# A change to a kernel

A Trainium2 kernel in raw Bass. Each change is traced through the code before it is run; then its result is given, and at the end why.

## The inputs

From the reference program:

~~~python
kernel_name = 'mk_lm_tower_d1_tok_ids2048_r4_ed7b90'
~~~

The reference program's inputs, by name, type and shape:

~~~text
x: int32 [2, 1024]
L0_tok_emb: float32 [12500, 75]
L0_tok_W: float32 [75, 512]
L0_tok_b: float32 [512]
L0_attn_W_qkv: float32 [1536, 512]
L0_attn_b_qkv: float32 [1536]
L0_attn_W_out: float32 [512, 512]
L0_attn_b_out: float32 [512]
L0_ffn_W1: float32 [7, 512, 512]
L0_ffn_Wg: float32 [7, 512, 512]
L0_ffn_W2: float32 [7, 512, 512]
L0_ffn_Ws1: float32 [512, 512]
L0_ffn_Wsg: float32 [512, 512]
L0_ffn_Ws2: float32 [512, 512]
L0_ffn_gate_w: float32 [512, 7]
L0_ffn_gate_b: float32 [7]
L0_ffn_biases: float32 [7]
~~~

## The kernel

This version passes the check below. Parts that the changes do not touch are left out, as marked.

~~~python
import collections
from contextlib import ExitStack
import concourse.bass as bass
from concourse import mybir
ALU = mybir.AluOpType
ACT = mybir.ActivationFunctionType
AXX = mybir.AxisListType.X
F32 = mybir.dt.float32
F32R = mybir.dt.float32r
BF16 = mybir.dt.bfloat16
I32 = mybir.dt.int32
P = 128
BATCH, SEQ = 2, 1024
TOKENS = BATCH * SEQ
TILES = TOKENS // P
TPB = SEQ // P
D = 512
DC = D // P
EMB = 75
EMBX = EMB + 2
HEADS, DK = 16, 32
# ... lines 22 to 25 left out
EXPERTS, TOPK = 7, 3
HID = 512
SLOTS = TOKENS * TOPK // P + EXPERTS - 1
# ... lines 29 to 33 left out
def products(pe, out, terms, before=None):
    last = None
    for i, (l, r) in enumerate(terms):
        if before:
            before(i)
        last = pe.matmul(out, l, r, start=(i == 0), stop=(i == len(terms) - 1))
    return last
def phase_a(nc, t, keep):
    ident, rt, rs, wq, wr, w2 = (keep[n] for n in ("ident", "rt", "rs", "wq", "wr", "w2"))
    with ExitStack() as ctx:
        sb = lambda n, s, d: ctx.enter_context(nc.sbuf_tensor("a_" + n, s, d))
        sem = lambda n: ctx.enter_context(nc.semaphore("a_" + n))
# ... lines 46 to 54 left out
        room = keep["q"][:, :, :].rearrange("p t d -> p (t d)")
# ... lines 56 to 61 left out
        ids = sb("ids", [P, TILES], I32)
        rows = sb("rows", [P, TILES, EMBX], F32)
        rsc = sb("rsc", [P, TILES, EMBX], F32)
        wch = sb("wch", [EMBX, 2, D], F32R)
        wct = sb("wct", [P, 2, DC, EMBX], F32R)
        scale = sb("scale", [EMBX, 1], F32)
# ... lines 68 to 72 left out
        ss = sb("ss", [P, TILES], F32)
        var = sb("var", [P, TILES], F32)
        rstd = sb("rstd", [P, TILES], F32)
        nhalf = sb("nhalf", [P, QT], F32)
        tok_in = sem("tok_in")
        w_in = [sem(f"w_in{c}") for c in range(DC)]
# ... lines 79 to 108 left out
        with nc.Block() as block:
            @block.sync
            def _(sp):
# ... lines 112 to 114 left out
                for c in range(DC):
# ... lines 116 to 124 left out
                const["end"](sp)
                sp.wait_ge(keep["out_w_in"], 16)
            @block.gpsimd
            def _(pool):
                pool.memset(rows[:, :, :], 1.0).then_inc(const_set, 1)
                pool.wait_ge(const_set, 1)
                pool.wait_ge(ids_in, 16)
                def gather(n):
                    pool.indirect_dma_start(out=rows[:, n, 0:EMB], out_offset=None, in_=t["emb"],
                                            in_offset=bass.IndirectOffsetOnAxis(ap=ids[:, n:n + 1], axis=0)
# ... lines 135 to 143 left out
                pool.affine_select(out=scale[:, :], in_=root[:, :], compare_op=ALU.not_equal, fill=1.0,
# ... lines 145 to 147 left out
                for n in range(QT, TILES):
                    gather(n)
                def root_of(g):
                    at = slice(g * QT, (g + 1) * QT)
                    pool.wait_ge(sq_ok, (g + 1) * QT)
                    pool.tensor_scalar(var[:, at], ss[:, at], 1.0 / D, LN_EPS, ALU.mult, ALU.add).then_inc(var_ok, 1)
# ... lines 154 to 157 left out
                for r in range(2):
                    for j in range(2):
                        pool.wait_ge((wqh_ok, wql_ok)[r], j + 1)
                        src = wq[:, r, j * D:(j + 1) * D].bitcast(F32).rearrange("p (a d) -> p a d", d=DK)
                        dst = wr[:, r, j * D:(j + 1) * D].rearrange("p (a d) -> p a d", d=DK)
                        for k in range(2):
                            pool.tensor_copy(dst[:, :, k * HF:(k + 1) * HF], src[:, :, (1 - k) * HF:(2 - k) * HF]
# ... lines 165 to 168 left out
            def _(pe):
# ... lines 170 to 172 left out
                def turn(kind, g):
                    k = turn_no(kind, g)
                    bank_free(k)
                    if kind == "w":
                        pe.wait_ge(wc_ok, 1)
                        for c in range(DC):
                            mm = pe.transpose(pt[k % 2][:, c * P:c * P + EMB + 1], wc[0:EMB + 1, c * P:(c + 1) * P],
                                              ident[0:EMB + 1, 0:EMB + 1])
                    else:
# ... lines 182 to 185 left out
                        src = rows if kind == "r" else rsc
                        for i in range(QT):
                            mm = pe.transpose(pt[k % 2][0:EMBX, i * P:(i + 1) * P], src[:, g * QT + i, :], ident[:, :])
                    mm.then_inc(pt_ps, 1)
                def embed(n):
# ... lines 191 to 198 left out
                    products(pe, ph[n % 2][:, :],
# ... lines 200 to 240 left out
            def _(act):
                def high(kind, g):
                    k = turn_no(kind, g)
                    act.wait_ge(pt_ps, k + 1)
                    if kind == "w":
                        act.wait_ge(const_set, 6)
                        act.activation(wct[:, 0, :, 0:EMB + 1],
                                       pt[k % 2][:, :].rearrange("p (c n) -> p c n", c=DC)[:, :, 0:EMB + 1], ACT.Copy
                                       ).then_inc(pth_ok, 1)
                    else:
                        act.activation((rt if kind == "r" else rs)[:, 0, g * GN:(g + 1) * GN], pt[k % 2][0:EMBX, :],
                                       ACT.Copy).then_inc(pth_ok, 1)
                def weight(c):
                    act.wait_ge(w_in[c], 16)
                    act.activation(wh[:, c, :], stage[:, c, :], ACT.Copy).then_inc(wh_ok, 1)
# ... lines 256 to 262 left out
                act.activation(w2[:, 0, :], wt, ACT.Copy).then_inc(w2h_ok, 1)
                act.wait_ge(wc_ok, 1)
                act.activation(wch[0:EMB + 1, 0, :], wc[0:EMB + 1, :], ACT.Copy).then_inc(wch_ok, 1)
# ... lines 266 to 275 left out
                act.activation(brh, brow, ACT.Copy).then_inc(brh_ok, 1)
# ... lines 277 to 283 left out
                for j in range(3):
                    act.wait_ge(fold, j + 1)
                    act.activation(wq[:, 0, j * D:(j + 1) * D], pw[j][0:EMBX, :], ACT.Copy).then_inc(wqh_ok, 1)
# ... lines 287 to 291 left out
            def _(dve):
                def low(kind, g):
                    k = turn_no(kind, g)
                    dve.wait_ge(pth_ok, k + 1)
                    if kind == "w":
                        dve.tensor_tensor(wct[:, 1, :, 0:EMB + 1],
                                          pt[k % 2][:, :].rearrange("p (c n) -> p c n", c=DC)[:, :, 0:EMB + 1],
                                          wct[:, 0, :, 0:EMB + 1].bitcast(F32), ALU.subtract).then_inc(ptl_ok, 1)
                    else:
                        dst = rt if kind == "r" else rs
                        at = slice(g * GN, (g + 1) * GN)
                        dve.tensor_tensor(dst[:, 1, at], pt[k % 2][0:EMBX, :], dst[:, 0, at].bitcast(F32),
                                          ALU.subtract).then_inc(ptl_ok, 1)
                def weight(c):
                    dve.wait_ge(wh_ok, c + 1)
                    dve.tensor_tensor(wl[:, c, :], stage[:, c, :], wh[:, c, :].bitcast(F32), ALU.subtract
                                      ).then_inc(wl_ok, 1)
                def scaled(g):
# ... lines 310 to 312 left out
                    dve.tensor_tensor(rsc[:, at, 0:EMB + 1], rows[:, at, 0:EMB + 1],
# ... lines 314 to 318 left out
                dve.tensor_scalar(wt, tw, scale[:, 0:1], None, ALU.mult).then_inc(wt_ok, 1)
                dve.wait_ge(wt_ok, 1)
                dve.tensor_reduce(total[0:E1, :], wt[0:E1, :], AXX, ALU.add).then_inc(wt_ok, 1)
# ... lines 322 to 324 left out
                dve.tensor_scalar(wc[0:E1, :], wt[0:E1, :], mean[0:E1, 0:1], None, ALU.subtract).then_inc(wc_ok, 1)
                dve.wait_ge(w2h_ok, 1)
                dve.tensor_tensor(w2[:, 1, :], wt, w2[:, 0, :].bitcast(F32), ALU.subtract).then_inc(w2_ok, 1)
                dve.wait_ge(wch_ok, 1)
                dve.wait_ge(wc_ok, 1)
                dve.tensor_tensor(wch[0:E1, 1, :], wc[0:E1, :], wch[0:E1, 0, :].bitcast(F32), ALU.subtract
# ... lines 331 to 337 left out
                dve.tensor_tensor(brl, brow, brh.bitcast(F32), ALU.subtract).then_inc(brl_ok, 1)
# ... lines 339 to 345 left out
                for j in range(3):
                    dve.wait_ge(wqh_ok, j + 1)
                    dve.tensor_tensor(wq[:, 1, j * D:(j + 1) * D], pw[j][0:EMBX, :],
                                      wq[:, 0, j * D:(j + 1) * D].bitcast(F32), ALU.subtract).then_inc(wql_ok, 1)
# ... lines 350 to 357 left out
def phase_b(nc, t, keep):
    vo, ident, identb, cs = keep["q"], keep["ident"], keep["identb"], keep["cs"]
    rs, wq, wr, q3t, k3t = keep["rs"], keep["wq"], keep["wr"], keep["q3t"], keep["k3t"]
    with ExitStack() as ctx:
        sb = lambda n, s, d: ctx.enter_context(nc.sbuf_tensor("b_" + n, s, d))
        sem = lambda n: ctx.enter_context(nc.semaphore("b_" + n))
        bank = lambda n: ctx.enter_context(nc.psum_tensor("b_" + n, [P, QB], F32))
        ST, RING = 2, 4
# ... lines 366 to 423 left out
        def spread(n, own, start, end):
            cost = [0.25 + width(piece) / QB for piece in own]
            return [(start + (end - start) * sum(cost[:i]) / sum(cost), ("score", n, piece))
                    for i, piece in enumerate(own)]
        def beside(n):
            out = spread(n, scores_of(0, 0), 0.02, 0.30) + [(0.36, ("maxima", n, 0))]
            if n + 1 == UNITS:
                return sorted(out + [(0.1 + 0.2 * c, ("out_w", n, c)) for c in range(DC)], key=lambda step: step[0])
# ... lines 432 to 437 left out
        def opening():
            value = iter(range(TILES))
# ... lines 440 to 480 left out
        for at in plan:
# ... lines 482 to 486 left out
        def ring_bank(at, i=0):
# ... lines 488 to 498 left out
        keep["out_wh"] = [q3t[:, 0, 0, c, :] for c in range(DC)]
        keep["out_wl"] = [q3t[:, 0, 1, c, :] for c in range(DC)]
        with nc.Block() as block:
            @block.sync
            def _(sp):
                def stack(n, b, p):
                    j, k = halves[p]
                    def send(src, row):
                        rows = slice(row * DK, (row + 1) * DK)
                        for h in range(HPG):
                            dst = q3t[rows, b, k, h, :] if j == 0 else k3t[rows, b, h, k * QB:(k + 1) * QB]
                            sp.dma_start(dst.bitcast(F32), src[h * DK:(h + 1) * DK, p % 2, :].bitcast(F32)
# ... lines 511 to 531 left out
            def _(pool):
                pool.memset(ones[:, :], 1.0).then_inc(set_, 1)
                pool.nop().then_inc(norm, 1)
                def step(kind, what, n, b, g):
                    if kind == "proj":
                        p, u = what, what % 2
                        pool.wait_ge(rotated, 2 * place[kind, n, p])
                        pool.tensor_tensor(rc[:, u, :], rc[:, u, :], rn[:, u, :], ALU.add).then_inc(roped, 1)
                    elif kind == "split":
# ... lines 541 to 545 left out
                        pool.tensor_tensor(lo[:, u, :], rc[:, u, :], hi[:, u, :].bitcast(F32), ALU.subtract
# ... lines 547 to 557 left out
            def _(pe):
                pe.nop().then_inc(pv, NB)
                def free(at, i=0):
# ... lines 561 to 563 left out
                    last, part = users[u - RING]
                    if last[0] == "proj":
                        pe.wait_ge(rotated, 2 * (place[last] - 1) + part + 1)
                    elif last[0] == "score":
                        pe.wait_ge(mx_ok, place[last])
                    else:
                        pe.wait_ge(mxt_ok, place[last])
                def project(n, b, g, p):
# ... lines 572 to 574 left out
                    for i, w in enumerate((wq, wr)):
                        free(("proj", n, p), i)
                        products(pe, ring_bank(("proj", n, p), i)[:, :],
                                 [(w[:, 0, cols], rs[:, 0, at]), (w[:, 0, cols], rs[:, 1, at]),
                                  (w[:, 1, cols], rs[:, 0, at])]).then_inc(turned, 1)
                def value(m):
# ... lines 581 to 584 left out
                    products(pe, acc[m % 2][:, :], [(rs[:, 0, at], wq[:, 0, cols]), (rs[:, 0, at], wq[:, 1, cols]),
# ... lines 586 to 624 left out
                def weigh(n, b, g, i, which):
                    (Q, kt), off = blocks[i], offset(i)
                    if which == 0:
                        if n == 0 and i == 0:
                            pe.wait_ge(v_ok, TILES)
# ... lines 630 to 654 left out
            def _(act):
                act.nop().then_inc(ex, ST)
                act.nop().then_inc(pv_out, 1)
                def step(kind, what, n, b, g):
                    if kind == "split":
# ... lines 660 to 664 left out
                        act.activation(hi[:, u, :], rc[:, u, :], ACT.Copy).then_inc(hi_ok, 1)
                    elif kind == "top":
# ... lines 667 to 669 left out
                        act.activation(dst, rc[h * DK:(h + 1) * DK, p % 2, :], ACT.Copy).then_inc(top_ok, 1)
                    elif kind == "value":
                        act.wait_ge(v_ps, what + 1)
                        act.activation(vo[:, what, :], acc[what % 2][:, :], ACT.Copy).then_inc(v_ok, 1)
                    elif kind == "maxima":
# ... lines 675 to 678 left out
                        act.activation(mxt[:, Q, :], ring_bank((kind, n, Q))[0:HPG * SPB, 0:P], ACT.Copy, scale=-1.0
                                       ).then_inc(mxt_ok, 1)
                    elif kind == "score_t":
# ... lines 682 to 686 left out
                        act.activation(e[:, j % (2 * HPG), 0:w], sc_t[j % ST][:, 0:w], ACT.Exp, scale=SCALE
                                       ).then_inc(ex, 1)
                    elif kind == "out_w":
                        act.wait_ge(keep["out_w_in"], 16)
                        act.activation(keep["out_wh"][what], keep["out_w"][:, what, :], ACT.Copy).then_inc(owh_ok, 1)
                    elif kind == "sum" and ends(what):
# ... lines 693 to 695 left out
                        act.activation(pvs[:, :], acc[0][:, :], ACT.Copy).then_inc(pv_out, 1)
                units(step)
            @block.vector
            def _(dve):
                dve.nop().then_inc(sum_out, 1)
                dve.nop().then_inc(rec_ok, RECS)
                def step(kind, what, n, b, g):
# ... lines 703 to 726 left out
                    elif kind == "out_w":
                        dve.wait_ge(owh_ok, what + 1)
                        dve.tensor_tensor(keep["out_wl"][what], keep["out_w"][:, what, :],
                                          keep["out_wh"][what].bitcast(F32), ALU.subtract).then_inc(owl_ok, 1)
# ... lines 731 to 742 left out
                dve.wait_ge(owl_ok, DC)
MATS = 3
class Weights:
    def __init__(self, nc, ctx, t):
        self.t = t
        self.W = ctx.enter_context(nc.sbuf_tensor("W", [P, 2, MATS, 2, DC, HID], F32R))
        self.stage = ctx.enter_context(nc.sbuf_tensor("stage", [P, MATS, DC * HID], F32))
        self.landed = [ctx.enter_context(nc.semaphore(f"w_landed{m}")) for m in range(MATS)]
        self.w_hi = ctx.enter_context(nc.semaphore("w_hi"))
        self.w_lo = ctx.enter_context(nc.semaphore("w_lo"))
    def part(self, l, m, part):
        return self.W[:, bass.ds(l % 2, 1), m, part, :, :].rearrange("p a c n -> p (a c n)")
# ... lines 755 to 763 stand in the diff
    def split_high(self, act, l, m):
        act.wait_ge(self.landed[m], l * 16 + 16)
        act.activation(self.part(l, m, 0), self.stage[:, m, :], ACT.Copy).then_inc(self.w_hi, 1)
    def split_low(self, dve, l, m):
        dve.wait_ge(self.w_hi, l * MATS + m + 1)
        dve.tensor_tensor(self.part(l, m, 1), self.stage[:, m, :], self.part(l, m, 0).bitcast(F32),
                          ALU.subtract).then_inc(self.w_lo, 1)
    def wait(self, pe, l, m):
        pe.wait_ge(self.w_lo, l * MATS + m + 1)
def phase_c(nc, t, keep, logits, weights):
    heads, ident, rt, w2 = keep["q"], keep["ident"], keep["rt"], keep["w2"]
    wh, wl = keep["out_wh"], keep["out_wl"]
    with ExitStack() as ctx:
        sb = lambda n, s, d: ctx.enter_context(nc.sbuf_tensor("c_" + n, s, d))
        sem = lambda n: ctx.enter_context(nc.semaphore("c_" + n))
        banks = lambda n, k: [ctx.enter_context(nc.psum_tensor(f"c_{n}{u}", [P, D], F32)) for u in range(k)]
        OB = 3
        ps_o, ps_x, ps_g = banks("ps_o", OB), banks("ps_x", 2), banks("ps_g", 2)
        gw = sb("gw", [P, DC, EXPERTS], F32)
        gb = sb("gb", [P, EXPERTS], F32)
        ah = sb("ah", [P, 2, D], F32R)
# ... lines 785 to 791 stand in the diff
        nhalf = sb("nhalf", [P, 1], F32)
        FIRST_SPLIT = 10
        held = sem("held")
        const_in = sem("const_in")
        const_set = sem("const_set")
        ah_ok = sem("ah_ok")
        al_ok = sem("al_ok")
        proj = sem("proj")
# ... lines 800 to 808 left out
        xt_ok = sem("xt_ok")
        gate = sem("gate")
        gate_ok = sem("gate_ok")
        def steps(*stages):
            for n in range(-3, TILES + 1):
                for f, lead in stages:
                    if 0 <= n + lead < TILES:
                        f(n + lead, (n + lead) % 2)
        with nc.Block() as block:
            @block.sync
            def _(sp):
                sp.dma_start(gw[:, :, :], t["gate_w"].rearrange("(c p) e -> p c e", p=P)).then_inc(const_in, 16)
# ... lines 821 to 825 left out
                def store_x(m, u):
                    sp.wait_ge(xn_ok, m + 1)
                    sp.dma_start(t["xn"][m * P:(m + 1) * P, :], xn[:, u, :]).then_inc(x_out[u], 16)
                steps((store_h, 1), (store_x, 0))
                for u in range(2):
                    sp.wait_ge(h_out[u], 8 * TILES)
                    sp.wait_ge(x_out[u], 8 * TILES)
# ... lines 833 to 841 left out
            def _(pe):
                def project(m, u):
# ... lines 844 to 847 left out
                    parts += [(a[:, u, c * P:(c + 1) * P], w[c])
                              for c in range(DC) for a, w in ((ah, wh), (ah, wl), (al, wh))]
                    products(pe, ps_o[m % OB][:, :], parts,
                             lambda i: pe.wait_ge(al_ok, m + 1) if i == 3 else None).then_inc(proj, 1)
                def turn(m, u):
                    pe.wait_ge(xn_ok, m + 1)
                    if m >= 2:
                        pe.wait_ge(xt_ok, m - 1)
                    for c in range(DC):
                        mm = pe.transpose(ps_x[u][:, c * P:(c + 1) * P], xn[:, u, c * P:(c + 1) * P], ident[:, :])
                    mm.then_inc(xt_ps, 1)
                def weigh(m, u):
                    pe.wait_ge(const_in, 32)
# ... lines 861 to 867 stand in the diff
            def _(act):
                def high(m, u):
                    if m >= 2:
                        act.wait_ge(proj, m - 1)
                    act.activation(ah[:, u, :], heads[:, m, :], ACT.Copy).then_inc(ah_ok, 1)
                def residual(m, u):
                    act.wait_ge(proj, m + 1)
                    if m >= 2:
                        act.wait_ge(h_out[u], (m // 2) * 16)
                        act.wait_ge(xn_ok, m - 1)
# ... lines 878 to 886 stand in the diff
                steps((high, 3), (residual, 1), (out, 0), (split, 0))
            @block.vector
            def _(dve):
                def low(m, u):
                    dve.wait_ge(ah_ok, m + 1)
                    dve.tensor_tensor(al[:, u, :], heads[:, m, :], ah[:, u, :].bitcast(F32), ALU.subtract
                                      ).then_inc(al_ok, 1)
                def measure(m, u):
# ... lines 895 to 897 left out
                    dve.nop().then_inc(held, 1)
# ... lines 899 to 902 left out
                    dve.tensor_scalar(mv[:, u, 1:2], mv[:, u, 1:2], LN_EPS, None, ALU.add).then_inc(var_ok, 1)
                def normalise(m, u):
# ... lines 905 to 908 left out
                    dve.tensor_scalar(xn[:, u, :], h[:, u, :], mv[:, u, 0:1], rstd[:, u, 0:1],
                                      ALU.subtract, ALU.mult).then_inc(xn_ok, 1)
                def logit(m, u):
                    dve.wait_ge(const_in, 32)
                    dve.wait_ge(gate, m + 1)
                    dve.tensor_tensor(logits[:, m, :], ps_g[u][:, 0:EXPERTS], gb[:, :], ALU.add).then_inc(gate_ok, 1)
                def split(m, u):
                    if 0 <= m - FIRST_SPLIT < MATS:
                        weights.split_low(dve, 0, m - FIRST_SPLIT)
                steps((low, 3), (normalise, 0), (measure, 1), (logit, -1), (split, 0))
                dve.wait_ge(gate_ok, TILES)
def routing(nc, ctx, t, logits, plan):
    E, T = EXPERTS, TILES
    PAD = 8
    sb = lambda n, s, d=F32: ctx.enter_context(nc.sbuf_tensor("r_" + n, s, d))
    sem = lambda n: ctx.enter_context(nc.semaphore("r_" + n))
# ... lines 925 to 928 left out
    before = sb("before", [P, P], BF16)
    ones_b = sb("ones_b", [P, P], BF16)
    marks = sb("marks", [P, T])
    slot_no = sb("slot_no", [P, SLOTS])
# ... lines 933 to 947 left out
    sp_ = sb("sp", [P, T, E])
# ... lines 949 to 966 left out
    at = sb("at", [P, SLOTS, E])
    at2 = sb("at2", [P, SLOTS, E])
    run1 = sb("run1", [P, SLOTS])
    isf = sb("isf", [P, SLOTS])
    later = sb("later", [P, SLOTS])
# ... lines 972 to 977 left out
    count = [0]
    def step(dve, ins):
        count[0] += 1
        ins.then_inc(c, 1)
        dve.wait_ge(c, count[0])
# ... lines 983 to 988 left out
    def constants(pool):
# ... lines 990 to 1001 left out
        pool.iota(slot_no[:, :], pattern=[[1, SLOTS]], base=0, channel_multiplier=0,
# ... lines 1003 to 1017 left out
    def select(dve):
# ... lines 1019 to 1022 left out
        step(dve, TT(lc[:, :, :], logits[:, :, :], te(m1[:, :]), ALU.subtract))
        dve.wait_ge(exp_ok, 1)
        step(dve, RED(s1[:, :], ex[:, :, :], AXX, ALU.add))
        step(dve, dve.reciprocal(r1[:, :], s1[:, :]))
        step(dve, TT(pr[:, :, :], ex[:, :, :], te(r1[:, :]), ALU.mult))
        step(dve, TT(bp[:, :, :], pr[:, :, :], over_t(bb[:, :]), ALU.add))
# ... lines 1029 to 1035 left out
        step(dve, TT(gts[:, :, :], gt[:, :, :], eqt[:, :, :], ALU.add))
        step(dve, RED(rank[:, :, :], pair(gts), AXX, ALU.add))
        step(dve, TS(sel[:, :, :], rank[:, :, :], TOPK - 0.5, None, ALU.is_lt))
        step(dve, dve.tensor_copy(selb[:, :, :], sel[:, :, :]))
        assert count[0] == SELECTED
    def rows(dve):
        TT, TS, RED = dve.tensor_tensor, dve.tensor_scalar, dve.tensor_reduce
        step(dve, TT(sp_[:, :, :], sel[:, :, :], pr[:, :, :], ALU.mult))
        step(dve, RED(s2[:, :], sp_[:, :, :], AXX, ALU.add))
# ... lines 1045 to 1048 left out
        for i in range(4):
            sh = 1 << i
            step(dve, TT(cum[:, i + 1, PAD:, :], cum[:, i, PAD:, :], cum[:, i, PAD - sh:PAD + T - sh, :], ALU.add))
# ... lines 1052 to 1054 left out
        step(dve, RED(nt[:, :], cnt[:, :, :], AXX, ALU.add))
        step(dve, TT(ntt[:, :, :], nt[:, :].unsqueeze(1).broadcast_to([P, E, E]), tri[:, :, :], ALU.mult))
        step(dve, RED(base[:, :], ntt[:, :, :], AXX, ALU.add))
        step(dve, TS(base128[:, :], base[:, :], float(P), None, ALU.mult))
        step(dve, TT(off[:, :, :], cum[:, 4, PAD:, :], cum[:, 0, PAD:, :], ALU.subtract))
        step(dve, TT(off2[:, :, :], ps[:, 0, 0:T * E].rearrange("p (t e) -> p t e", e=E), off[:, :, :], ALU.add))
        step(dve, TT(pos[:, :, :], off2[:, :, :], over_t(base128[:, :]), ALU.add))
    def place(dve):
        TT, TS, RED = dve.tensor_tensor, dve.tensor_scalar, dve.tensor_reduce
        for k in range(TOPK):
            step(dve, TS(is_k[:, k, :, :], rank[:, :, :], float(k), None, ALU.is_equal))
            step(dve, TT(pos_k[:, k, :, :], is_k[:, k, :, :], pos[:, :, :], ALU.mult))
            step(dve, RED(plan["row"][:, k, :], pos_k[:, k, :, :], AXX, ALU.add))
            step(dve, TT(w_k[:, k, :, :], is_k[:, k, :, :], w[:, :, :], ALU.mult))
            step(dve, RED(plan["pair"][:, k, :, 1:2].bitcast(F32).rearrange("p t o -> p (t o)"),
                     w_k[:, k, :, :], AXX, ALU.add))
        assert count[0] == PLACED
    def by_slot(a):
        return a.unsqueeze(2).broadcast_to([P, SLOTS, E])
    def by_expert(a):
        return a.unsqueeze(1).broadcast_to([P, SLOTS, E])
    def pick(dve, slot_value, expert_value, op, weight, out):
        step(dve, dve.tensor_tensor(at[:, :, :], by_slot(slot_value), by_expert(expert_value), op))
        step(dve, dve.tensor_tensor(at2[:, :, :], at[:, :, :], by_expert(weight), ALU.mult))
        step(dve, dve.tensor_reduce(out, at2[:, :, :], AXX, ALU.add))
    def runs(dve):
# ... lines 1081 to 1083 left out
        step(dve, RED(run_of[:, :], sot[:, :, :], AXX, ALU.add))
# ... lines 1085 to 1087 left out
    def loads(dve):
        TT, TS, RED = dve.tensor_tensor, dve.tensor_scalar, dve.tensor_reduce
        step(dve, TS(later[:, :], run1[:, :], 1.0, None, ALU.add))
        pick(dve, later[:, :], run_of[:, :], ALU.is_equal, num_some[:, :], plan["next"][:, :])
        step(dve, dve.tensor_copy(plan["load"][:, :], isf[:, :]))
        step(dve, TS(plan["run"][:, :], run1[:, :], -1.0, None, ALU.add))
        for r in range(2):
            step(dve, TS(s1[:, 0:E], run_of[:, :], float(r), None, ALU.is_equal))
            step(dve, TT(s2[:, 0:E], s1[:, 0:E], num_some[:, :], ALU.mult))
            step(dve, RED(plan["first"][:, r:r + 1], s2[:, 0:E], AXX, ALU.add))
        assert count[0] == ROUTED
    return {"load": load, "constants": constants, "exponentials": exponentials, "prefixes": prefixes,
            "dve": (select, rows, place, runs, loads), "steps": c, "constants_ok": pset}
SELECTED, PLACED, ROUTED = 13, 45, 67
class Step:
    def __init__(self, n, at, r, routed):
        self.n, self.at, self.r, self.u, self.routed = n, at, r % 4, r % 2, routed
        self.known = isinstance(n, int)
        self.first = self.known and n == 0
    @staticmethod
    def of(n):
        return Step(n, n - TILES if n >= TILES else n, n, n >= TILES)
    def near(self, k):
        if self.known:
            return Step.of(self.n + k) if self.n + k < TILES + SLOTS else None
        return Step(self.n + k, self.at + k, self.r + k, self.routed)
    def uses(self, size):
        return (self.at - self.r % size) // size + 1
def experts(nc, t, keep, logits, plan, weights):
    ident = keep["ident"]
    N = TILES + SLOTS
    assert TILES % 4 == 0 and D == HID
    with ExitStack() as ctx:
        sb = lambda n, s, d: ctx.enter_context(nc.sbuf_tensor("e_" + n, s, d))
# ... lines 1122 to 1128 stand in the diff
        hl = sb("hl", [P, HID], F32R)
        pairs = sb("pairs", [P, 4, 2], I32)
# ... lines 1131 to 1137 stand in the diff
        xl_ok = sem("xl_ok")
        g_ps = sem("g_ps")
        u_ps = sem("u_ps")
        sg_ok = sem("sg_ok")
        hs_ok = sem("hs_ok")
        h_ps = sem("h_ps")
        hh_ok = sem("hh_ok")
        hl_ok = sem("hl_ok")
        y_ps = sem("y_ps")
        y_ok = sem("y_ok")
        held = sem("held")
        added = sem("added")
        y_free = sem("y_free")
        idx_ok = sem("idx_ok")
        sent = [[sem(f"sent{u}{k}") for k in range(TOPK)] for u in range(2)]
# ... lines 1153 to 1168 stand in the diff
            return eng.value_load(plan[tab][0:1, bass.ds(slot, 1)], min_val=lo, max_val=hi)
        def run_of(eng, a):
            return value(eng, "run", a.at, 0, EXPERTS - 1)
        with nc.allow_low_precision(reason="whole numbers, written as int32"), nc.Block() as block:
            @block.sync
            def _(sp):
                def load_pairs(a):
                    sp.dma_start(pairs[:, a.r, :], t["table"][bass.ds(a.at * P, P), :]).then_inc(pair_in[a.r], 16)
# ... lines 1177 to 1183 stand in the diff
                            for u in range(2):
# ... lines 1185 to 1196 stand in the diff
                    elif a.routed:
                        with sp.If(value(sp, "load", a.at, 0, 1) > 0):
                            weights.load(sp, run_of(sp, a) + 3, value(sp, "next", a.at, 0, EXPERTS - 1))
                        sp.nop()
                steps(sp, body)
                runs = run_of(sp, Step.of(N - 1))
                for m in range(MATS):
                    sp.wait_ge(weights.landed[m], runs * 16 + 64)
                    sp.nop().then_inc(held, 1)
            @block.gpsimd
            def _(pool):
                def gather(a):
                    pool.wait_ge(pair_in[a.r], a.uses(4) * 16)
                    pool.nop().then_inc(held, 1)
                    pool.indirect_dma_start(out=x[:, a.u, :], out_offset=None, in_=t["xn"],
                                            in_offset=bass.IndirectOffsetOnAxis(ap=pairs[:, a.r, 0:1], axis=0)
# ... lines 1213 to 1230 stand in the diff
                            pool.wait_ge(sent[u][k], (tile - u) // 2 * 16)
                    pool.tensor_copy(idx[:, u, :], plan["row"][:, :, bass.ds(tile, 1)].rearrange("p k a -> p (k a)")
                                     ).then_inc(idx_ok, 1)
                    pool.tensor_copy(sent_pair[:, u, :, 0:1], plan["pair"][:, :, bass.ds(tile, 1), 0:1]
                                     .rearrange("p k a w -> p k (a w)")).then_inc(idx_ok, 1)
                    pool.tensor_copy(sent_pair[:, u, :, 1:2].bitcast(F32),
                                     plan["pair"][:, :, bass.ds(tile, 1), 1:2].bitcast(F32)
                                     .rearrange("p k a w -> p k (a w)")).then_inc(idx_ok, 1)
                    pool.wait_ge(idx_ok, tile * 3 + 3)
                    pool.nop().then_inc(held, 1)
                    for k in range(TOPK):
# ... lines 1242 to 1255 stand in the diff
                    if not a.routed and (not a.known or SEND <= a.n < SEND + TILES // 2):
                        for u in range(2):
# ... lines 1258 to 1270 stand in the diff
                def three(out, ah, al, l, m):
                    return products(pe, out, [(a[:, c * P:(c + 1) * P], weights.chunk(l, m, part, c))
                                              for c in range(DC) for a, part in ((ah, 0), (ah, 1), (al, 0))])
                def load_of(a):
                    return run_of(pe, a) + 1 if a.routed else 0
                def down(a):
                    l = load_of(a)
                    weights.wait(pe, l, 2)
                    pe.wait_ge(hl_ok, a.n + 1)
# ... lines 1280 to 1286 stand in the diff
                    pe.wait_ge(xl_ok, a.n + 1)
                    if not a.first:
                        pe.wait_ge(sg_ok, a.n)
                    three(ps_g[:, :], xh[:, a.u, :], xl[:, a.u, :], l, 0).then_inc(g_ps, 1)
                    weights.wait(pe, l, 1)
# ... lines 1292 to 1298 stand in the diff
                    pe.wait_ge(hs_ok, a.n + 1)
                    if not a.first:
                        pe.wait_ge(hl_ok, a.n)
                    for c in range(DC):
                        mm = pe.transpose(ps_h[:, c * P:(c + 1) * P], hs[:, c * P:(c + 1) * P], ident[:, :])
                    mm.then_inc(h_ps, 1)
                    if a.known and a.n == 2:
                        route["prefixes"](pe)
                steps(pe, body)
# ... lines 1308 to 1327 stand in the diff
                            weights.split_high(act, 2, m)
                    elif a.routed:
                        with act.If(value(act, "load", a.at, 0, 1) > 0):
# ... lines 1331 to 1345 stand in the diff
                    act.activation(hh[:, :], ps_h[:, :], ACT.Copy).then_inc(hh_ok, 1)
                    if a.known and a.n == 1:
                        route["exponentials"](act)
                    for m in split_at.get(a.n, ()) if a.known else ():
                        weights.split_high(act, 1, m)
                    split(a, (1, 2))
                steps(act, body)
                out(Step.of(N - 1))
            @block.vector
# ... lines 1355 to 1361 stand in the diff
                        for m in mats:
                            weights.split_low(dve, 2, m)
                    elif a.routed:
                        with dve.If(value(dve, "load", a.at, 0, 1) > 0):
# ... lines 1366 to 1371 stand in the diff
                    dve.wait_ge(u_ps, a.n + 1)
# ... lines 1373 to 1378 stand in the diff
                    if a.known and 1 <= a.n <= len(route["dve"]):
                        route["dve"][a.n - 1](dve)
                    for m in split_at.get(a.n, ()) if a.known else ():
                        weights.split_low(dve, 1, m)
                    split(a, (1, 2))
                steps(dve, body)
def setup(nc, ctx, t, keep):
    ident, identb, cs = keep["ident"], keep["identb"], keep["cs"]
    zeros = ctx.enter_context(nc.sbuf_tensor("zeros", [P, D], F32))
    none = ctx.enter_context(nc.sbuf_tensor("none", [P, SLOTS, 2], I32))
# ... lines 1389 to 1395 left out
    def clear(sp):
        sp.wait_ge(zero, 1)
        sp.dma_start(t["xn"][TOKENS:TOKENS + P, :], zeros[:, :]).then_inc(cleared, 16)
# ... lines 1399 to 1401 left out
    def end(sp):
        sp.wait_ge(cs_in, 16)
        sp.wait_ge(cleared, 48)
    def make(pool):
# ... lines 1406 to 1414 left out
        pool.iota(none[:, :, 0:1], pattern=[[0, SLOTS]], base=TOKENS, channel_multiplier=1).then_inc(none_ok, 1)
# ... lines 1416 to 1418 left out
    return {"load": load, "clear": clear, "end": end, "make": make, "made": made, "cs_in": cs_in}
def build(nc, t):
# ... lines 1421 to 1425 left out
    t["xn"] = nc.dram_tensor("xn", [TOKENS + P, D], F32).ap()
    t["table"] = nc.dram_tensor("table", [SLOTS * P, 2], I32).ap()
    with ExitStack() as ctx:
        sb = lambda n, s, d: ctx.enter_context(nc.sbuf_tensor(n, s, d))
        keep = {
            "ident": sb("ident", [P, P], F32), "identb": sb("identb", [P, P], BF16),
            "mask_q": sb("mask_q", [P, P], BF16), "mask_k": sb("mask_k", [P, P], BF16),
        }
        logits = sb("logits", [P, TILES, EXPERTS], F32)
        plan = {
            "row": sb("plan_row", [P, TOPK, TILES], I32), "pair": sb("plan_pair", [P, TOPK, TILES, 2], I32),
            "run": sb("plan_run", [P, SLOTS], I32), "load": sb("plan_load", [P, SLOTS], I32),
            "next": sb("plan_next", [P, SLOTS], I32), "first": sb("plan_first", [P, 2], I32),
        }
        keep["q"] = sb("v", [P, TILES, D], F32)
        weights = Weights(nc, ctx, t)
        room = weights.W[:, :, :, :, :, :].rearrange("p a m r c n -> p (a m r c n)")
        spare = weights.stage[:, :, :].rearrange("p m n -> p (m n)")
        heads_room = BATCH * HPG * SEQ
        keep["k3t"] = room[:, 0:heads_room].rearrange("p (b h s) -> p b h s", b=BATCH, h=HPG)
        at = MATS * 2 * DC * HID
        keep["q3t"] = room[:, at:at + heads_room].rearrange("p (b k h s) -> p b k h s", b=BATCH, k=SEQ // QB, h=HPG)
        keep["rs"] = room[0:EMBX, heads_room:heads_room + 2 * TOKENS].rearrange("p (r n) -> p r n", r=2)
        keep["mxt"] = room[96:96 + HPG * QB // P, heads_room:heads_room + 2 * P].rearrange("p (k q) -> p k q", k=2)
        keep["wq"] = room[0:EMBX, at + heads_room:at + heads_room + 6 * D].rearrange("p (r n) -> p r n", r=2)
        keep["out_w"] = spare[:, 0:DC * D].rearrange("p (c n) -> p c n", c=DC)
        keep["cs"] = spare[:, DC * D:DC * D + 2 * SEQ].rearrange("p (r n) -> p r n", r=2)
        keep["brow"] = spare[0:1, DC * D + 2 * SEQ:DC * D + 2 * SEQ + 3 * D]
        keep["rc"], keep["rn"] = (spare[:, DC * D + 2 * SEQ + i * 2 * QB:DC * D + 2 * SEQ + (i + 1) * 2 * QB
                                        ].rearrange("p (j n) -> p j n", j=2) for i in range(2))
        at += heads_room + 6 * D
        keep["hi"] = room[:, at:at + 2 * QB].rearrange("p (j n) -> p j n", j=2)
        keep["out_w_in"] = ctx.enter_context(nc.semaphore("out_w_in"))
        with ExitStack() as c2:
# ... lines 1460 to 1462 left out
            with nc.sbuf_tensor("wr", [EMBX, 2, 2 * D], F32R) as keep["wr"]:
# ... lines 1464 to 1475 left out
def kernel(x, L0_tok_emb, L0_tok_W, L0_tok_b, L0_attn_W_qkv, L0_attn_b_qkv, L0_attn_W_out, L0_attn_b_out,
# ... lines 1477 to 1482 left out
    arrays = {
        "ids": a(x).reshape(TILES, P).T,
# ... lines 1485 to 1503 left out
~~~

## The check

Each version is built for the chip and then run in the instruction-level simulator with its race detector on. The run must end, and the outputs must be finite and agree with the reference within bounds. A version can fail by a data race, a semaphore race, a deadlock, NaN or inf, wrong values, a read of memory that it has not written, or a refusal by the build. The simulator fills memory that was never written with NaN and refuses most reads of bytes that still belong to an earlier tile.

## Change 1, to the kernel above

~~~diff
--- before.py
+++ after.py
@@ -755,9 +755,9 @@
     def chunk(self, l, m, part, c):
         return self.W[:, bass.ds(l % 2, 1), m, part, c, :].rearrange("p a n -> p (a n)")
     def load(self, sp, l, expert=None):
-        if not (isinstance(l, int) and l == 0):
-            sp.wait_ge(self.w_lo, l * MATS)
         for m in range(MATS):
+            if not (isinstance(l, int) and l == 0):
+                sp.wait_ge(self.w_lo, l * MATS + (m + 1 - MATS))
             src = self.t[("ws1", "wsg", "ws2")[m]] if expert is None else \
                 self.t[("w1", "wg", "w2")[m]][bass.ds(expert, 1), :, :, :].rearrange("a p c n -> p (a c) n")
             sp.dma_start(self.stage[:, m, :].rearrange("p (c n) -> p c n", c=DC), src).then_inc(self.landed[m], 16)
@@ -785,7 +785,6 @@
         al = sb("al", [P, 2, D], F32R)
         h = sb("h", [P, 2, D], F32)
         xn = sb("xn", [P, 2, D], F32)
-        xt = sb("xt", [P, 2, D], F32)
         stats = sb("stats", [P, 2, 6], F32)
         mv = sb("mv", [P, 2, 2], F32)
         rstd = sb("rstd", [P, 2, 1], F32)
@@ -861,7 +860,7 @@
                     pe.wait_ge(xt_ok, m + 1)
                     if m >= 2:
                         pe.wait_ge(gate_ok, m - 1)
-                    products(pe, ps_g[u][:, 0:EXPERTS], [(xt[:, u, c * P:(c + 1) * P], gw[:, c, :]) for c in range(DC)]
+                    products(pe, ps_g[u][:, 0:EXPERTS], [(heads[:, m, c * P:(c + 1) * P], gw[:, c, :]) for c in range(DC)]
                              ).then_inc(gate, 1)
                 steps((project, 2), (weigh, -1), (turn, 0))
             @block.scalar
@@ -878,9 +877,7 @@
                     act.activation(h[:, u, :], ps_o[m % OB][:, :], ACT.Copy).then_inc(h_ok, 1)
                 def out(m, u):
                     act.wait_ge(xt_ps, m + 1)
-                    if m >= 2:
-                        act.wait_ge(gate, m - 1)
-                    act.activation(xt[:, u, :], ps_x[u][:, :], ACT.Copy).then_inc(xt_ok, 1)
+                    act.activation(heads[:, m, :], ps_x[u][:, :], ACT.Copy).then_inc(xt_ok, 1)
                 def split(m, u):
                     if 0 <= m - FIRST_SPLIT < MATS:
                         weights.split_high(act, 0, m - FIRST_SPLIT)
@@ -1122,7 +1119,10 @@
         sem = lambda n: ctx.enter_context(nc.semaphore("e_" + n))
         ps = lambda n: ctx.enter_context(nc.psum_tensor("e_" + n, [P, HID], F32))
         ps_g, ps_u, ps_x, ps_y, ps_h = ps("ps_g"), ps("ps_u"), ps("ps_x"), ps("ps_y"), ps("ps_h")
-        x, y, sg, hs = keep["q"][:, 0:2, :], keep["q"][:, 2:4, :], keep["q"][:, 4, :], keep["q"][:, 5, :]
+        room = keep["q"]
+        x, y = room[:, 0:2, :], room[:, 2:4, :]
+        sg = sb("sg", [P, HID], F32)
+        hs = sb("hs", [P, HID], F32)
         xh = sb("xh", [P, 2, D], F32R)
         xl = sb("xl", [P, 2, D], F32R)
         hh = sb("hh", [P, HID], F32R)
@@ -1131,7 +1131,8 @@
         idx = sb("idx", [P, 2, TOPK], I32)
         sent_pair = sb("sent_pair", [P, 2, TOPK, 2], I32)
         pair_in = [sem(f"pair_in{r}") for r in range(4)]
-        x_in = [sem(f"x_in{u}") for u in range(2)]
+        r_in = [sem(f"r_in{u}") for u in range(4)]
+        stored = [sem(f"stored{u}") for u in range(4)]
         xg_in = [sem(f"xg_in{u}") for u in range(2)]
         x_ps = sem("x_ps")
         xh_ok = sem("xh_ok")
@@ -1153,16 +1154,17 @@
         route = routing(nc, ctx, t, logits, plan)
         RUNS_KNOWN = 5
         SEND = 4
-        split_at = {TILES - 4: (0, 1), TILES - 3: (2,)}
+        split_at = {TILES - 7: (0,), TILES - 6: (1,), TILES - 5: (2,)}
         def steps(eng, body):
-            for start, end, first, last, unroll in ((0, TILES, 6, 4, 2), (TILES, N, 2, 4, 4)):
+            for start, end, first, last, unroll in ((0, TILES, TILES, 0, 1), (TILES, N, 2, 4, 4)):
                 count, rest = divmod(end - start - first - last, unroll)
                 assert rest == 0
                 for n in range(start, start + first):
                     body(Step.of(n))
-                with eng.Fori(0, count) as i:
-                    for u in range(unroll):
-                        body(Step(i * unroll + (start + first + u), i * unroll + (first + u), first + u, start > 0))
+                if count:
+                    with eng.Fori(0, count) as i:
+                        for u in range(unroll):
+                            body(Step(i * unroll + (start + first + u), i * unroll + (first + u), first + u, start > 0))
                 for n in range(end - last, end):
                     body(Step.of(n))
         def value(eng, tab, slot, lo, hi):
@@ -1177,7 +1179,24 @@
                 def load_first(r):
                     weights.load(sp, r + 1, sp.value_load(plan["first"][0:1, r:r + 1], min_val=0, max_val=EXPERTS - 1))
                 route["load"](sp)
+                def load_residual(m):
+                    sp.wait_ge(xl_ok, m + 1)
+                    if m >= 4:
+                        sp.wait_ge(r_in[m % 4], m // 4 * 16)
+                    sp.dma_start(room[:, m, :], t["out"][m * P:(m + 1) * P, :]).then_inc(r_in[m % 4], 16)
+                def store(m):
+                    sp.wait_ge(y_ok, m + 1)
+                    if m >= 4:
+                        sp.wait_ge(stored[m % 4], m // 4 * 16)
+                    sp.dma_start(t["out"][m * P:(m + 1) * P, :], room[:, m, :]).then_inc(stored[m % 4], 16)
+                load_residual(0)
                 def body(a):
+                    if a.known and a.n + 1 < TILES:
+                        load_residual(a.n + 1)
+                    if a.known and 2 <= a.n <= TILES:
+                        store(a.n - 2)
+                    if a.known and a.n == TILES:
+                        store(TILES - 1)
                     pair = a.near(3)
                     if pair and pair.routed:
                         if pair.known and pair.at == 0:
@@ -1185,12 +1204,12 @@
                                 for k in range(TOPK):
                                     sp.wait_ge(sent[u][k], TILES // 2 * 16)
                         if not a.first and a.near(-1).routed:
-                            sp.wait_ge(added, a.n * 16)
+                            sp.wait_ge(added, a.at * 16)
                         load_pairs(pair)
                     if a.known and a.n == RUNS_KNOWN:
                         sp.wait_ge(route["steps"], ROUTED)
                         load_first(0)
-                    if a.known and a.n == TILES - 3:
+                    if a.known and a.n == TILES - 4:
                         load_first(1)
                     if a.routed and a.known and a.at == 0:
                         weights.load(sp, 3, value(sp, "next", 0, 0, EXPERTS - 1))
@@ -1213,18 +1232,16 @@
                                             ).then_inc(xg_in[a.u], 16)
                 def add(a):
                     pool.wait_ge(y_ok, a.n + 1)
-                    if not a.first:
-                        pool.wait_ge(added, a.n * 16)
-                        pool.nop().then_inc(y_free, 1)
+                    if a.known and a.at == 0:
+                        for u in range(4):
+                            pool.wait_ge(stored[u], TILES // 4 * 16)
+                    else:
+                        pool.wait_ge(added, a.at * 16)
+                    pool.nop().then_inc(y_free, 1)
                     pool.nop().then_inc(held, 1)
-                    if a.routed:
-                        pool.indirect_dma_start(out=t["out"],
-                                                out_offset=bass.IndirectOffsetOnAxis(ap=pairs[:, a.r, 0:1], axis=0),
-                                                in_=y[:, a.u, :], in_offset=None, compute_op=ALU.add
-                                                ).then_inc(added, 16)
-                    else:
-                        pool.dma_start(t["out"][bass.ds(a.at * P, P), :], y[:, a.u, :], accum_op=ALU.add
-                                       ).then_inc(added, 16)
+                    pool.indirect_dma_start(out=t["out"],
+                                            out_offset=bass.IndirectOffsetOnAxis(ap=pairs[:, a.r, 0:1], axis=0),
+                                            in_=y[:, a.u, :], in_offset=None, compute_op=ALU.add).then_inc(added, 16)
                 def send(tile, u):
                     for k in range(TOPK):
                         if not isinstance(tile, int) or tile >= 2:
@@ -1242,14 +1259,16 @@
                         pool.indirect_dma_start(
                             out=t["table"], out_offset=bass.IndirectOffsetOnAxis(ap=idx[:, u, k:k + 1], axis=0),
                             in_=sent_pair[:, u, k, :], in_offset=None).then_inc(sent[u][k], 16)
-                pool.nop().then_inc(y_free, 1)
                 route["constants"](pool)
                 def body(a):
                     rows = a.near(2)
                     if rows and rows.routed:
-                        pool.wait_ge(x_ps, a.n + 1)
+                        if a.routed:
+                            pool.wait_ge(x_ps, a.at + 1)
+                        else:
+                            pool.wait_ge(stored[rows.at], 16)
                         gather(rows)
-                    if not a.first:
+                    if a.routed and not (a.known and a.at == 0):
                         add(a.near(-1))
                     if a.known and a.n == SEND:
                         pool.wait_ge(route["steps"], PLACED)
@@ -1258,13 +1277,12 @@
                             send(a.at * 2 + (u - 2 * SEND), u)
                 steps(pool, body)
                 add(Step.of(N - 1))
-                pool.wait_ge(added, N * 16)
+                pool.wait_ge(added, SLOTS * 16)
             @block.tensor
             def _(pe):
                 def turn_x(a):
-                    pe.wait_ge((xg_in if a.routed else x_in)[a.u], a.uses(2) * 16)
-                    if not a.first:
-                        pe.wait_ge(xl_ok, a.n)
+                    pe.wait_ge(xg_in[a.u], a.uses(2) * 16)
+                    pe.wait_ge(xl_ok, a.n)
                     for c in range(DC):
                         mm = pe.transpose(ps_x[:, c * P:(c + 1) * P], x[:, a.u, c * P:(c + 1) * P], ident[:, :])
                     mm.then_inc(x_ps, 1)
@@ -1280,7 +1298,6 @@
                     if not a.first:
                         pe.wait_ge(y_ok, a.n)
                     three(ps_y[:, :], hh, hl, l, 2).then_inc(y_ps, 1)
-                turn_x(Step.of(0))
                 def body(a):
                     l = load_of(a)
                     weights.wait(pe, l, 0)
@@ -1292,7 +1309,7 @@
                     if not a.first:
                         pe.wait_ge(hs_ok, a.n)
                     three(ps_u[:, :], xh[:, a.u, :], xl[:, a.u, :], l, 1).then_inc(u_ps, 1)
-                    if a.near(1):
+                    if a.near(1) and a.near(1).routed:
                         turn_x(a.near(1))
                     if not a.first:
                         down(a.near(-1))
@@ -1308,20 +1325,19 @@
                 down(Step.of(N - 1))
             @block.scalar
             def _(act):
-                def load_x(a):
-                    act.dma_start(x[:, a.u, :], t["xn"][bass.ds(a.at * P, P), :]).then_inc(x_in[a.u], 16)
                 def x_high(a):
-                    act.wait_ge(x_ps, a.n + 1)
-                    act.activation(xh[:, a.u, :], ps_x[:, :], ACT.Copy).then_inc(xh_ok, 1)
-                    rows = a.near(2)
-                    if rows and not rows.routed:
-                        load_x(rows)
+                    if a.routed:
+                        act.wait_ge(x_ps, a.at + 1)
+                    src = ps_x[:, :] if a.routed else room[:, a.n, :]
+                    act.activation(xh[:, a.u, :], src, ACT.Copy).then_inc(xh_ok, 1)
                 def out(a):
                     act.wait_ge(y_ps, a.n + 1)
-                    if not a.first:
-                        act.wait_ge(y_free, a.n)
-                    scale = pairs[:, a.r, 1:2].bitcast(F32) if a.routed else 1.0
-                    act.activation(y[:, a.u, :], ps_y[:, :], ACT.Copy, scale=scale).then_inc(y_ok, 1)
+                    if a.known and a.at < 2:
+                        act.wait_ge(stored[a.at + 2], 16)
+                    else:
+                        act.wait_ge(y_free, a.at)
+                    act.activation(y[:, a.u, :], ps_y[:, :], ACT.Copy, scale=pairs[:, a.r, 1:2].bitcast(F32)
+                                   ).then_inc(y_ok, 1)
                 def split(a, mats):
                     if a.routed and a.known and a.at == 0:
                         for m in mats:
@@ -1331,15 +1347,13 @@
                             for m in mats:
                                 weights.split_high(act, run_of(act, a) + 2, m)
                         act.nop()
-                load_x(Step.of(0))
-                load_x(Step.of(1))
                 x_high(Step.of(0))
                 def body(a):
                     act.wait_ge(g_ps, a.n + 1)
                     act.activation(sg[:, :], ps_g[:, :], ACT.Silu).then_inc(sg_ok, 1)
                     if a.near(1):
                         x_high(a.near(1))
-                    if not a.first:
+                    if a.routed and not (a.known and a.at == 0):
                         out(a.near(-1))
                     split(a, (0,))
                     act.wait_ge(h_ps, a.n + 1)
@@ -1355,7 +1369,8 @@
             def _(dve):
                 def x_low(a):
                     dve.wait_ge(xh_ok, a.n + 1)
-                    dve.tensor_tensor(xl[:, a.u, :], ps_x[:, :], xh[:, a.u, :].bitcast(F32), ALU.subtract
+                    src = ps_x[:, :] if a.routed else room[:, a.n, :]
+                    dve.tensor_tensor(xl[:, a.u, :], src, xh[:, a.u, :].bitcast(F32), ALU.subtract
                                       ).then_inc(xl_ok, 1)
                 def split(a, mats):
                     if a.routed and a.known and a.at == 0:
@@ -1366,6 +1381,10 @@
                             for m in mats:
                                 weights.split_low(dve, run_of(dve, a) + 2, m)
                         dve.nop()
+                def out(m):
+                    dve.wait_ge(y_ps, m + 1)
+                    dve.wait_ge(r_in[m % 4], (m // 4 + 1) * 16)
+                    dve.tensor_tensor(room[:, m, :], ps_y[:, :], room[:, m, :], ALU.add).then_inc(y_ok, 1)
                 x_low(Step.of(0))
                 def body(a):
                     dve.wait_ge(sg_ok, a.n + 1)
@@ -1373,6 +1392,8 @@
                     dve.tensor_tensor(hs[:, :], ps_u[:, :], sg[:, :], ALU.mult).then_inc(hs_ok, 1)
                     if a.near(1):
                         x_low(a.near(1))
+                    if a.known and 1 <= a.n <= TILES:
+                        out(a.n - 1)
                     split(a, (0,))
                     dve.wait_ge(hh_ok, a.n + 1)
                     dve.tensor_tensor(hl[:, :], ps_h[:, :], hh[:, :].bitcast(F32), ALU.subtract).then_inc(hl_ok, 1)
~~~

### Trace

1. The hunks in order.
 - `Weights.load`: one wait `l * MATS` becomes three waits on `w_lo`, one per `m`.
 - Phase C: `xt` goes; `out` writes `heads[:, m, :]`, `weigh` reads it, and the `gate` wait in `out` goes.
 - Experts, buffers: `x`, `y` stay in `room[:, 0:4]`; `sg`, `hs` become own tensors. Semaphores: `x_in` out, `r_in[4]` and `stored[4]` in.
 - `split_at` is now 9, 10, 11; the shared half is fully unrolled.
 - Sync: `load_residual`, `store`, the `added` count by `a.at`, second first-load at step 12.
 - Pool: shared add gone, `y_free` and `x_ps` counts rebased. PE: `turn_x` for routed steps only.
 - Scalar: `load_x` gone, `x_high` reads `room`, `out` only for routed steps. Vector: `x_low` reads `room`, new `out(m)`.

2. `load`. Is stage `m` free at the wait? The value is `l*3 + m - 2`, which equals `(l-1)*3 + m + 1`, exactly the count after `split_low(l-1, m)`. For l=1 that is 1, 2, 3; for l=2, 4, 5, 6. `split_low` waits for `w_hi` of the same part, so the scalar read of the stage is finished too. All `w_lo` increments come from one engine in order. Closed.

3. Phase C, tile m. Who still reads `heads[:, m, :]` when `out(m)` overwrites it? `high(m)` and `low(m)`. `out` waits `xt_ps >= m+1`; `turn(m)` waits `xn_ok >= m+1`. That normalised tile depends on the projection, which waits `al_ok >= m+1`, and `low` waits `ah_ok >= m+1`. Both reads are complete. `weigh` waits `xt_ok >= m+1`. Nothing overwrites the tile later in the phase, so the removed `gate` wait has no job left. `ps_x` keeps its own `xt_ok >= m-1`. The four column blocks hold feature chunk by token, the layout that `ps_x` had in the experts phase. The operands stay F32 against F32 `gw`.

4. Start of experts. `x_high(0)` reads `room[:, 0, :]` with no wait; phase C's block has ended. `load_residual(0)` overwrites it after `xl_ok >= 1`. `x_low(0)` waits `xh_ok >= 1`, so both reads precede the DMA. For m=15, sync body 14 waits `xl_ok >= 16`, produced in vector body 14.

5. WAR on `xh`, `xl`. In body a the scalar engine has `g_ps >= a+1`, which follows the up products of step a-1 in PE order, and matmuls complete in program order by the Trainium skill's TensorE page. `x_low(a+1)` follows `u_ps >= a+1`. Closed.

6. Residual add. `out(m)` waits `y_ps >= m+1` and `r_in[m%4] >= (m//4+1)*16`. Can another load fill that count? Load m+4 is issued only after its wait for `(m//4+1)*16`, so two loads never share a semaphore in flight, which the DMA page of the Trainium skill warns about. Load m+4 also needs `xl_ok >= m+5` from vector body m+3, past `out(m)` in body m+1. The operands are one PSUM input and one SBUF input, F32 output: legal. `down(m+1)` waits `y_ok >= m+1` before reusing `ps_y`.

7. Store. `store(m)` waits `y_ok >= m+1`. Bodies 2 to 15 store 0 to 13; body 16 stores 14 and 15. `Step.of(16)` is known, since `first` is 2 in the routed half. Vector body 16 runs `out(15)`. `y_ok` then gets scalar increments: could one count early? The first, from slot 0, needs `y_ps >= 17`; `down(16)` waits `y_ok >= 16`, so all vector increments came first.

8. Deadlock around step 16. Sync body 16 blocks on `y_ok >= 16`. That needs `down(15)` in PE body 16, after `turn_x` of slots 0 (body 15) and 1. Their gathers are in pool bodies 14 and 15, needing pairs loaded in sync bodies 13 and 14 and `stored[0]`, `stored[1]` at 16, given by early stores. No cycle. Next, `weights.load(sp, 3)` waits 7, 8, 9, from vector body 16's splits; they need load 2, issued in sync body 12. That needs 4, 5, 6, done in bodies 9 to 11. Load 1 is issued in sync body 5 after `ROUTED`, reached at the end of vector body 5. Closed.

9. `x` over `room[:, 0:2]`. Slot 0 gather waits `stored[0] >= 16`: `store(0)` only, since `store(4)` is issued after that value. Slot 2, pool body 16, waits `x_ps >= 1`, the transpose of slot 0. `x_ps` now counts routed turns alone, and scalar waits `a.at + 1` likewise. `turn_x` waits `xl_ok >= a.n`, so `ps_x` is free.

10. `y` over `room[:, 2:4]`. Slot 0 is known: `stored[2] >= 16`. Slot 1: is it known? It is written from body 18, the first loop trip, `at = i*4 + 1`, so `known` is false. The wait is then `y_free >= 1`. Does that cover `store(3)`? Pool's `add` of slot 0 waits all four `stored` at 64 before its `y_free` increment. It does. For slot 2, `y_free >= 2` comes after `added >= 16`, so slot 0's add has read `y[0]`. Slot 53: `y_free >= 53`, from the add of slot 52, after `added >= 832`, adds 0 to 51.

11. `added`. Sync body with `at` waits `at*16` before reloading the pairs of slot `at-1`; exactly `at` adds are then complete. The final wait is 54*16 = 864. DRAM `out`: the first accumulate follows all sixteen stores, so no accumulate meets a store. Accumulates wait for each other.

12. Unrolling. `divmod(0, 1)` gives no loop; the routed half has (54-6)/4 = 12 trips, rest 0. Sends: `2*a.n - 8 + u` for n = 4..11 gives tiles 0..15, all int; `sent` reaches 128, as sync waits. Weight splits of l=1 go to buffer 1, which the shared steps do not read.

13. Space. `sg` and `hs` add 4096 bytes. Fixed tensors in `build` total 158,608 bytes per partition; the printed expert tensors about 16.5 KB. About 37.7 KB of the about 212,800 remain for `routing`. Its sizes stand partly in left-out lines; from names and shapes some 30 to 35 KB is plausible, so the total cannot be formed exactly. This stays a residual risk, not a finding. Semaphores grow by six.

14. Weighing. No race, wrong count or cycle was found. The riskiest new access is the write of slot 1 into `room[:, 3, :]` in the first loop trip, closed by `pool.wait_ge(stored[u], TILES // 4 * 16)` ahead of `y_free`. The forecast is a pass, with SBUF space as the main alternative.

Verdict before the run: it passes the check (chance of passing: 83 in 100).

### Result

The version passed the check. It also gave the right result on a Trainium2 chip.

## Why change 1 passed

A near version failed with a semaphore race:

~~~text
SemaphoreRace: DVE (I-13587) waits for semaphore $204 e_r_in >= 16, which can be met by SP (I-7948) (incremented it to 16) and also by SP (I-7952) (incremented it to 48): on hardware the wait may pass after either.
~~~

From that version to this one:

~~~diff
--- before.py
+++ after.py
@@ -1132,6 +1132,6 @@
         sent_pair = sb("sent_pair", [P, 2, TOPK, 2], I32)
         pair_in = [sem(f"pair_in{r}") for r in range(4)]
-        r_in = sem("r_in")
-        stored = sem("stored")
+        r_in = [sem(f"r_in{u}") for u in range(4)]
+        stored = [sem(f"stored{u}") for u in range(4)]
         xg_in = [sem(f"xg_in{u}") for u in range(2)]
         x_ps = sem("x_ps")
@@ -1182,8 +1182,12 @@
                 def load_residual(m):
                     sp.wait_ge(xl_ok, m + 1)
-                    sp.dma_start(room[:, m, :], t["out"][m * P:(m + 1) * P, :]).then_inc(r_in, 16)
+                    if m >= 4:
+                        sp.wait_ge(r_in[m % 4], m // 4 * 16)
+                    sp.dma_start(room[:, m, :], t["out"][m * P:(m + 1) * P, :]).then_inc(r_in[m % 4], 16)
                 def store(m):
                     sp.wait_ge(y_ok, m + 1)
-                    sp.dma_start(t["out"][m * P:(m + 1) * P, :], room[:, m, :]).then_inc(stored, 16)
+                    if m >= 4:
+                        sp.wait_ge(stored[m % 4], m // 4 * 16)
+                    sp.dma_start(t["out"][m * P:(m + 1) * P, :], room[:, m, :]).then_inc(stored[m % 4], 16)
                 load_residual(0)
                 def body(a):
@@ -1230,5 +1234,6 @@
                     pool.wait_ge(y_ok, a.n + 1)
                     if a.known and a.at == 0:
-                        pool.wait_ge(stored, TILES * 16)
+                        for u in range(4):
+                            pool.wait_ge(stored[u], TILES // 4 * 16)
                     else:
                         pool.wait_ge(added, a.at * 16)
@@ -1262,5 +1267,5 @@
                             pool.wait_ge(x_ps, a.at + 1)
                         else:
-                            pool.wait_ge(stored, (rows.at + 1) * 16)
+                            pool.wait_ge(stored[rows.at], 16)
                         gather(rows)
                     if a.routed and not (a.known and a.at == 0):
@@ -1329,5 +1334,5 @@
                     act.wait_ge(y_ps, a.n + 1)
                     if a.known and a.at < 2:
-                        act.wait_ge(stored, (a.at + 3) * 16)
+                        act.wait_ge(stored[a.at + 2], 16)
                     else:
                         act.wait_ge(y_free, a.at)
@@ -1379,5 +1384,5 @@
                 def out(m):
                     dve.wait_ge(y_ps, m + 1)
-                    dve.wait_ge(r_in, (m + 1) * 16)
+                    dve.wait_ge(r_in[m % 4], (m // 4 + 1) * 16)
                     dve.tensor_tensor(room[:, m, :], ps_y[:, :], room[:, m, :], ALU.add).then_inc(y_ok, 1)
                 x_low(Step.of(0))
~~~

The easiest place to break was the residual hand-over. Sync loads tile m into `room[:, m, :]` and the vector engine adds it in `out(m)`. Sync runs ahead. `load_residual(2)` waits only for `xl_ok >= 3`, which `x_low(2)` supplies in vector body 1, just before `out(0)` waits.

With one `r_in`, loads 0, 1 and 2 can all be in flight under that wait. The message says so: `e_r_in >= 16` "can be met by SP (I-7948)" and by the SP increment to 48, likely the loads of tiles 0 and 2.

The deciding rule is in the message and in the Trainium skill's DMA page. A DMA's 16 increments come from engines that finish independently, so a wait that counts one DMA can be met by a later DMA on the same semaphore, unless the later one is ordered after that wait or after the increments that it counts.

Here tiles 0 and 4 share `r_in[0]`, but `sp.wait_ge(r_in[m % 4], m // 4 * 16)` holds load 4 until load 0 has landed. Load 4 also needs `xl_ok >= 5`, from vector body 3, after `out(0)` in body 1. `stored` gets the same split and the same wait, so `stored[rows.at] >= 16` means `store(0)` or `store(1)` alone. The message does not name `stored`. The near version on a chip: not run.

The trace in hindsight. Step 6 decided it. It asked whether a later load could fill the count, and closed that with the `m >= 4` wait and with `xl_ok >= m+5` falling after `out(m)`. Step 9 did the same for `stored[0]`. The fixed total of 158,608 bytes, the expert tensors at 16,488 and the remainder of about 37.7 KB all recount. Step 13's "30 to 35 KB is plausible" for `routing` was a guess over left-out lines; the build settles that everything fits. Step 14 named the slot 1 write into `room[:, 3, :]` as riskiest. That access is closed as stated, while the near version broke at the `r_in` wait.

To carry over. When a change adds a stream of DMAs issued ahead of their consumer, check at each wait which later DMAs may already be in flight on the same semaphore. For one that the wait does not count, give each in-flight slot its own semaphore, make the issuer wait for the previous DMA on it, or order the later DMA after the consumer's wait.
